# A change to a kernel

A Trainium2 kernel in Tile for eight cores. Each change is traced through the code before it is run; then its result is given, and at the end why.

## The inputs

From the reference program:

~~~python
kernel_name = 'mk_perceiver_d1_seqx_r4_670a15'
~~~

The reference program's inputs, by name, type and shape, before any split over the cores:

~~~text
x: bfloat16 [4, 256, 256]
ctx_1024: bfloat16 [4, 4096, 256]
L0_xattn_w1_w: bfloat16 [256, 256]
L0_xattn_w1_b: bfloat16 [256]
L0_xattn_w2_w: bfloat16 [256, 512]
L0_xattn_w2_b: bfloat16 [256]
L0_attn_q_w: bfloat16 [256, 256]
L0_attn_q_b: bfloat16 [256]
L0_attn_k_w: bfloat16 [256, 256]
L0_attn_k_b: bfloat16 [256]
L0_attn_v_w: bfloat16 [256, 256]
L0_attn_v_b: bfloat16 [256]
L0_attn_o_w: bfloat16 [256, 256]
L0_attn_o_b: bfloat16 [256]
L0_ffn_gate_w: bfloat16 [8, 256]
L0_ffn_wg: bfloat16 [8, 1024, 256]
L0_ffn_wu: bfloat16 [8, 1024, 256]
L0_ffn_wd: bfloat16 [8, 256, 1024]
~~~

## The kernel

This version passes the check below.

~~~python
import ml_dtypes
import numpy as np
from concourse import bass, mybir
from concourse.replica_groups import get_hbm_peer
BF = mybir.dt.bfloat16
F32 = mybir.dt.float32
I32 = mybir.dt.int32
ACTF = mybir.ActivationFunctionType
OP = mybir.AluOpType
AX = mybir.AxisListType
GROUPS = [list(range(8))]
NEG = -1.0e30
CAP = 64
def input_shard_spec():
    pair = ("core_a", "core_b")
    return {
        "x": (pair, None, None),
        "ctx_1024": (pair, "hbm", None),
    }
def kernel(tc, ins, outs):
    nc = tc.nc
    PE = nc.tensor
    V = nc.vector
    A = nc.scalar
    G = nc.gpsimd
    ident_np = np.eye(128, dtype=np.float32)
    tri_np = np.triu(np.ones((128, 128), np.float32), 1)
    iota_np = np.tile(np.arange(1, 129, dtype=np.float32)[None, :], (128, 1))
    parity = (np.arange(128) // 16) % 2
    par_np = np.stack([1 - parity, parity], axis=1).astype(np.float32)
    const_np = np.concatenate([ident_np, tri_np, iota_np, par_np], axis=1).astype(ml_dtypes.bfloat16)
    q = np.arange(128) % 64
    blk = np.arange(128) // 64
    k = np.arange(128)
    ok = (k[None, :] >= q[:, None]) & (k[None, :] <= q[:, None] + 64)
    first = ok & ((blk[:, None] == 1) | (k[None, :] >= 64))
    mask_np = np.where(np.stack([first, ok]), 0.0, NEG).astype(ml_dtypes.bfloat16)
    const_d = nc.inline_tensor(const_np, name="const_tab")
    mask_d = nc.inline_tensor(mask_np, name="mask_tab")
    with (
        tc.tile_pool(name="sb", bufs=1) as sb,
        tc.tile_pool(name="wk", bufs=2) as wk,
        tc.tile_pool(name="pT", bufs=1, space=bass.MemoryType.PSUM) as pT,
    ):
        def T(shape, dt, name):
            return sb.tile(shape, dt, name=name)
        ring = {"lo": 0, "hi": 2}
        def bank(i, name):
            return pT.tile([128, 512], F32, name=name, tag=f"b{i}")
        def ps2(name="s"):
            ring["lo"] = (ring["lo"] + 1) % 4
            return bank((ring["lo"] + 3) % 4, name)
        def ps(name="m"):
            ring["hi"] = (ring["hi"] + 1) % 4
            return bank(4 + (ring["hi"] + 3) % 4, name)
        def pt(name="t"):
            return ps(name)[:].bitcast(BF)
        wgT = T([128, 2, 1024], BF, "wgT")
        wuT = T([128, 2, 1024], BF, "wuT")
        wdT = T([128, 8, 256], BF, "wdT")
        cst = T([128, 386], BF, "cst")
        x_bf = T([128, 2, 256], BF, "x_bf")
        x_all = T([128, 2, 256], BF, "x_all")
        ctx = T([128, 16, 256], BF, "ctx")
        w1n = T([128, 2, 256], BF, "w1n")
        w1T = T([128, 2, 256], BF, "w1T")
        ctxT = T([128, 2, 2048], BF, "ctxT")
        w2T = T([128, 4, 256], BF, "w2T")
        wT = {nm: T([128, 2, 256], BF, "wT_" + nm) for nm in ("q", "k", "v", "o")}
        mask = T([128, 128], BF, "mask")
        wgn = T([128, 8, 256], BF, "wgn")
        wun = T([128, 8, 256], BF, "wun")
        wdn = T([128, 2, 1024], BF, "wdn")
        wsrc = {nm: ins[f"L0_ffn_{nm}"] for nm in ("wg", "wu", "wd")}
        xin = ins["x"][0]
        csrc = ins["ctx_1024"][0]
        cnat = csrc.rearrange("(n p) d -> p n d", p=128)
        def expert_view(nm, e):
            return wsrc[nm][bass.ds(e, 1), :, :].rearrange("a (n p) d -> p (a n) d", p=128)
        with tc.manual_schedule(engines={mybir.EngineType.SP, mybir.EngineType.Activation}):
            nc.sync.dma_start(out=x_all[:], in_=xin.rearrange("(n p) d -> p n d", p=128))
            A.dma_start(out=cst[:], in_=const_d[:, :])
            nc.sync.dma_start(out=w1n[:], in_=ins["L0_xattn_w1_w"].rearrange("(n p) d -> p n d", p=128))
            for i in range(2):
                nc.sync.dma_start_transpose(out=ctxT[:, :, 1024 * i : 1024 * i + 1024], in_=csrc[1024 * i : 1024 * i + 1024, :])
            for i in range(2):
                nc.sync.dma_start(out=ctx[:, 8 * i : 8 * i + 8, :], in_=cnat[:, 8 * i : 8 * i + 8, :])
            nc.sync.dma_start_transpose(out=w2T[:], in_=ins["L0_xattn_w2_w"][:, :])
            for nm in ("q", "k", "v", "o"):
                nc.sync.dma_start_transpose(out=wT[nm][:], in_=ins[f"L0_attn_{nm}_w"][:, :])
            pid = nc.sync.partition_id()
            half = pid % 2
            nc.sync.dma_start(out=mask[:], in_=mask_d[bass.ds(half, 1), :, :].rearrange("a p k -> (a p) k"))
            nc.sync.dma_start(out=wgn[:], in_=expert_view("wg", pid))
            A.preload_act_table_set("natural_log_exp_and_others")
        b1r = T([2, 128], BF, "b1r")
        G.dma_start(out=b1r[:], in_=ins["L0_xattn_w1_b"].rearrange("(n p) -> n p", p=128))
        brow = T([8, 128], BF, "brow")
        b2r = T([1, 256], BF, "b2r")
        obr = T([1, 256], BF, "obr")
        gaten = T([8, 256], BF, "gaten")
        wno = T([128, 2, 256], BF, "wno")
        G.dma_start(out=gaten[:], in_=ins["L0_ffn_gate_w"][:, :])
        for r, nm in ((0, "v"), (2, "q"), (4, "k"), (6, "o")):
            G.dma_start(out=brow[r : r + 2, :], in_=ins[f"L0_attn_{nm}_b"].rearrange("(n p) -> n p", p=128))
        G.dma_start(out=b2r[:], in_=ins["L0_xattn_w2_b"].rearrange("(a n) -> a n", a=1))
        G.dma_start(out=obr[:], in_=ins["L0_attn_o_b"].rearrange("(a n) -> a n", a=1))
        G.dma_start(out=wno[:], in_=ins["L0_attn_o_w"].rearrange("(n p) d -> p n d", p=128))
        ident = cst[:, 0:128]
        tri = cst[:, 128:256]
        iota = cst[:, 256:384]
        ones = T([128, 128], BF, "ones")
        V.memset(ones[:], 1.0)
        one = ones[0:1, :]
        zero = T([128, 512], BF, "zero")
        V.memset(zero[:], 0.0)
        epsb = T([128, 1], F32, "epsb")
        V.memset(epsb[:], 1e-5)
        def tr(dst, src):
            PE.transpose(dst, src, ident[0 : src.shape[0], 0 : src.shape[0]])
        def warm(n, b):
            p = bank(b, "warm")
            for _ in range(n):
                PE.matmul(p[:, 0:512], lhsT=zero[:, 0:128], rhs=zero[:], start=True, stop=True)
        def stats(src, nm):
            st = wk.tile([128, 6], F32, name="st" + nm)
            V.bn_stats(out=st[:], in_=src)
            return st, wk.tile([128, 2], F32, name="mv" + nm), wk.tile([128, 1], F32, name="rs" + nm)
        def inv_std(mv, rs):
            A.activation(rs[:], mv[:, 1:2], ACTF.Ln, bias=epsb[:, 0:1])
            A.activation(rs[:], rs[:], ACTF.Exp, scale=-0.5)
            return mv, rs
        def rstd(src, nm):
            st, mv, rs = stats(src, nm)
            V.bn_aggr(out=mv[:], in_=st[:])
            return inv_std(mv, rs)
        def layernorm(src, dst, nm):
            mv, rs = rstd(src, nm)
            V.tensor_scalar(dst, src, mv[:, 0:1], rs[:, 0:1], OP.subtract, OP.mult)
        h1 = T([128, 2, 256], BF, "h1")
        b1c = T([128, 2], F32, "b1c")
        b1s = T([128, 2], F32, "b1s")
        h1T = T([128, 2, 256], BF, "h1T")
        bfT = T([128, 2, 256], BF, "bfT")
        negm = T([128, 2, 2], F32, "negm")
        ssum = T([128, 2, 2, 2], F32, "ssum")
        negM = T([128, 2], F32, "negM")
        av = T([128, 2, 2], F32, "av")
        cv = T([128, 2, 2], F32, "cv")
        stot = T([128, 2], F32, "stot")
        rtot = T([128, 2], F32, "rtot")
        lse = T([128, 2], F32, "lse")
        own = T([128, 2], F32, "own")
        zA = T([128, 130], F32, "zA")
        zB = T([128, 128], F32, "zB")
        rA = T([128, 130], F32, "rA")
        rB = T([128, 128], F32, "rB")
        zs = {1: zA[:].bitcast(BF)[:, 0:256], 0: zB[:].bitcast(BF)}
        zr = {0: rA[:].bitcast(BF)[:, 0:256], 1: rB[:].bitcast(BF)}
        units = [(1, 0), (1, 1), (0, 0), (0, 1)]
        cps, sps, pr, ptp, prT, ozp, oTt, z0 = {}, {}, {}, {}, {}, {}, {}, {}
        def s_mm(u, c):
            t, kh = units[u]
            sps[u, c] = bank(2 * (u % 2) + c, "s")
            for dc in range(2):
                k0 = 1024 * kh + 512 * c
                PE.matmul(sps[u, c][:], lhsT=bfT[:, dc, t * 128 : t * 128 + 128], rhs=ctxT[:, dc, k0 : k0 + 512], start=dc == 0, stop=dc == 1)
        cm = {}
        def s_max(u, c):
            t, kh = units[u]
            cm[u, c] = wk.tile([128, 1], F32, name=f"cm{c}")
            V.tensor_reduce(cm[u, c][:], sps[u, c][:], AX.X, OP.max, negate=True)
            if c == 1:
                V.tensor_tensor(negm[:, t, kh : kh + 1], cm[u, 0][:], cm[u, 1][:], OP.min)
        def s_exp(u, c):
            t, kh = units[u]
            pr[u, c] = wk.tile([128, 4, 128], BF, name=f"pr{c}")
            A.activation(
                pr[u, c][:].rearrange("p a b -> p (a b)"), sps[u, c][:], ACTF.Exp,
                bias=negm[:, t, kh : kh + 1], accum_out=ssum[:, t, kh, c : c + 1],
            )
        def stats_max(t):
            V.tensor_tensor(negM[:, t : t + 1], negm[:, t, 0:1], negm[:, t, 1:2], OP.min)
            A.activation(av[:, t, :], negm[:, t, :], ACTF.Exp, bias=negM[:, t : t + 1], scale=-1.0)
        def stats_sum(t):
            V.tensor_mul(ssum[:, t], av[:, t, :].unsqueeze(2).to_broadcast([128, 2, 2]), ssum[:, t])
            V.tensor_reduce(stot[:, t : t + 1], ssum[:, t].rearrange("p a b -> p (a b)"), AX.X, OP.add)
        def stats_log(t):
            A.activation(lse[:, t : t + 1], stot[:, t : t + 1], ACTF.Ln)
        def stats_end(t):
            V.reciprocal(rtot[:, t : t + 1], stot[:, t : t + 1])
            V.tensor_scalar_mul(cv[:, t, :], av[:, t, :], rtot[:, t : t + 1])
        def stats_lse(t):
            V.tensor_sub(zA[:, 129 - t : 130 - t], lse[:, t : t + 1], negM[:, t : t + 1])
        def pt_mm(u, c):
            ptp[u, c] = bank(4 + c, "pp")[:].bitcast(BF)
            for j in range(4):
                tr(ptp[u, c][:, j * 128 : j * 128 + 128], pr[u, c][:, j, :])
        def pt_cp(u, c, op):
            prT[u, c] = wk.tile([128, 4, 128], BF, name=f"prT{c}")
            op(prT[u, c][:].rearrange("p a b -> p (a b)"), ptp[u, c][:, 0:512])
        def o_mm(u, dcs=(0, 1)):
            t, kh = units[u]
            if 0 in dcs:
                ozp[u] = bank((6, 7, 6, 2)[u], "oz")
            for dc in dcs:
                for j in range(8):
                    PE.matmul(ozp[u][:, dc * 128 : dc * 128 + 128], lhsT=ctx[:, 8 * kh + j, dc * 128 : dc * 128 + 128], rhs=prT[u, j // 4][:, j % 4, :], start=j == 0, stop=j == 7)
        def o_cp(u, op):
            oTt[u] = wk.tile([128, 2, 128], BF, name="oT")
            op(oTt[u][:].rearrange("p a b -> p (a b)"), ozp[u][:, 0:256])
        def z_mm(u):
            for dc in range(2):
                PE.matmul(ozp[u][:, 256:512], lhsT=oTt[u][:, dc, :], rhs=w2T[:, 2 + dc, :], start=dc == 0, stop=dc == 1)
        def z_out(u):
            t, kh = units[u]
            if kh == 0:
                z0[t] = wk.tile([128, 256], F32, name="z0")
                A.mul(z0[t][:], ozp[u][:, 256:512], cv[:, t, 0:1])
            else:
                V.scalar_tensor_tensor(zs[t], ozp[u][:, 256:512], cv[:, t, 1:2], z0[t][:], OP.mult, OP.add)
        def send(dst, src, stream):
            with tc.collective(replica_groups=GROUPS, shared_outs=[dst[:]], sems=1, stream=stream) as cc:
                (recv,) = cc.sems
                for arm in tc.SwitchCoreId(engines=[mybir.EngineType.Pool], n=128):
                    peer = get_hbm_peer(arm.pa)
                    cc.remote_dma(
                        dst[:], src[:], remote_sem=recv, pid=peer.peer_pid,
                        routing_id=peer.peer_routing_id, dma_engine_mask=peer.peer_dma_mask,
                    )
                cc.wait_inc(recv, 16, acquire=[dst[:]])
        gT = T([128, 2, 8], BF, "gT")
        pm = T([128, 2], F32, "pm")
        bcol = T([128, 8], F32, "bcol")
        bvb = T([128, 8], BF, "bvb")
        bqm = T([128, 2], F32, "bqm")
        obr2 = T([1, 256], BF, "obr2")
        cb = T([128, 2], F32, "cb")
        wp = T([128, 2], F32, "wp")
        wo = T([128, 2], F32, "wo")
        dg = T([128, 3, 128], BF, "dg")
        x1 = T([128, 2, 256], BF, "x1")
        h2 = T([128, 2, 256], BF, "h2")
        h2o = T([128, 2, 128], BF, "h2o")
        h2p = T([128, 2, 64], BF, "h2p")
        QT = T([128, 2, 2, 128], BF, "QT")
        KT = T([128, 2, 192], BF, "KT")
        Va = T([128, 2, 16, 32], BF, "Va")
        G.memset(Va[:], 1.0)
        nm4 = [T([128, 4], BF, f"nm4_{j}") for j in range(4)]
        Pw = [T([128, 4, 128], BF, f"Pw{j}") for j in range(4)]
        PwT = [T([128, 4, 128], BF, f"PwT{j}") for j in range(4)]
        rec = T([128, 16, 1], F32, "rec")
        att = T([128, 16, 16], BF, "att")
        attT = T([128, 2, 128], BF, "attT")
        x2 = T([128, 256], BF, "x2")
        x1T = T([128, 2, 128], BF, "x1T")
        wog = T([128, 2, 2, 8], BF, "wog")
        rowg = T([1, 2, 8], BF, "rowg")
        h3 = T([128, 256], BF, "h3")
        top = T([128, 8], F32, "top")
        sel = T([128, 8], BF, "sel")
        pos = T([128, 8], F32, "pos")
        S0 = [T([128, 4, CAP], BF, f"S0{i}") for i in range(2)]
        nv1 = T([128, 1], F32, "nv1")
        ew = T([128, 8], F32, "ew")
        den = T([128, 1], F32, "den")
        wgt = T([128, 8], F32, "wgt")
        wov = T([128, 8], F32, "wov")
        cntf = T([1, 1], F32, "cntf")
        cnti = T([1, 1], I32, "cnti")
        W0 = T([128, 4, 8, 16], BF, "W0")
        W0T = T([128, 4, 128], BF, "W0T")
        xs = [T([128, 8, CAP], BF, f"xs{i}") for i in range(2)]
        xe = [T([128, 8, CAP], BF, f"xe{i}") for i in range(2)]
        ye = T([128, 4, 256], BF, "ye")
        allr = T([128, 8, 256], BF, "allr")
        gsum = T([8, 1], F32, "gsum")
        gcen = T([8, 256], BF, "gcen")
        gscr = T([8, 256], BF, "gscr")
        def part_mm(k, raw, p):
            src, m = raw[k // 2], k % 2
            for i in range(8):
                if k < 4:
                    tr(p[:, i * 128 : i * 128 + 128], src[:, i, m * 128 : m * 128 + 128])
                else:
                    tr(p[:, i * 128 : i * 128 + 128], src[:, i % 2, (4 * m + i // 2) * 128 : (4 * m + i // 2) * 128 + 128])
        def part_cp(k, dst, p, h, op):
            out, m = dst[k // 2], k % 2
            view = out[:, m, 512 * h : 512 * h + 512] if k < 4 else out[:, 4 * m + 2 * h : 4 * m + 2 * h + 2, :].rearrange("p a b -> p (a b)")
            op(view, p[:, 512 * h : 512 * h + 512])
        eps = {}
        def e_mm(k, b):
            eps[k] = bank(b, "ep")[:].bitcast(BF)
            part_mm(k, (wgn, wun, wdn), eps[k])
        def e_cp(k, h, op):
            part_cp(k, (wgT, wuT, wdT), eps[k], h, op)
        basep = {}
        def make_base(t):
            basep[t] = bank(t, "bs")
            PE.matmul(basep[t][:, 0:256], lhsT=one, rhs=b2r[:], start=True, stop=False)
            PE.matmul(basep[t][:, 0:256], lhsT=ident, rhs=x_bf[:, t, :], start=False, stop=False)
            for dc in range(2):
                PE.matmul(basep[t][:, 0:256], lhsT=h1T[:, dc, t * 128 : t * 128 + 128], rhs=w2T[:, dc, :], start=False, stop=False)
        DV, AC = V.tensor_copy, A.copy
        eng = mybir.EngineType
        with tc.manual_schedule(engines={eng.PE, eng.Activation, eng.DVE}):
            G.tensor_scalar(pm[:], cst[:, 384:386], 0.25, None, OP.mult)
            warm(6, 0)
            vhalf = V.partition_id() % 2
            xd = {0: x_all[:, bass.ds(vhalf, 1), :].rearrange("p a d -> p (a d)"), 1: x_all[:, bass.ds(1 - vhalf, 1), :].rearrange("p a d -> p (a d)")}
            wtr = bank(3, "w1t")[:].bitcast(BF)
            for dc in range(2):
                for n in range(2):
                    tr(wtr[:, dc * 256 + n * 128 : dc * 256 + n * 128 + 128], w1n[:, n, dc * 128 : dc * 128 + 128])
            ln = {1: rstd(xd[1], "a1")}
            A.copy(w1T[:].rearrange("p a b -> p (a b)"), wtr[:, 0:512])
            ln[0] = rstd(xd[0], "a0")
            def h1_out(t):
                V.tensor_scalar(h1[:, t, :], xd[t], ln[t][0][:, 0:1], ln[t][1][:, 0:1], OP.subtract, OP.mult)
            h1_out(1)
            hp, bp = {}, {}
            def bf_tr(t):
                hp[t] = bank(7 - t, "hp")[:].bitcast(BF)
                for dc in range(2):
                    tr(hp[t][:, dc * 128 : dc * 128 + 128], h1[:, t, dc * 128 : dc * 128 + 128])
            def bf_cp(t):
                DV(h1T[:, :, t * 128 : t * 128 + 128], hp[t][:, 0:256].rearrange("p (a b) -> p a b", a=2))
            def bf_mm(t):
                bp[t] = bank(5 - t, "bp")
                for kc in range(2):
                    for dc in range(2):
                        PE.matmul(bp[t][:, kc * 128 : kc * 128 + 128], lhsT=w1T[:, dc, kc * 128 : kc * 128 + 128], rhs=h1T[:, dc, t * 128 : t * 128 + 128], start=dc == 0, stop=dc == 1)
            def bf_out(t):
                for kc in range(2):
                    V.tensor_scalar(bfT[:, kc, t * 128 : t * 128 + 128], bp[t][:, kc * 128 : kc * 128 + 128], b1c[:, kc : kc + 1], 1.0 / 16.0, OP.add, OP.mult)
            A.activation(gscr[:], gaten[:], ACTF.Copy, scale=-1.0 / 256.0, accum_out=gsum[:])
            A.activation(gcen[:], gaten[:], ACTF.Identity, bias=gsum[:, 0:1])
            bf_tr(1)
            tr(hp[1][:, 512:514], b1r[:])
            warm(1, 0)
            bf_cp(1)
            DV(b1c[:], hp[1][:, 512:514])
            V.tensor_scalar_mul(b1s[:], b1c[:], 1.0 / 16.0)
            h1_out(0)
            bf_mm(1)
            bf_tr(0)
            bf_out(1)
            bf_cp(0)
            for t in range(2):
                DV(x_bf[:, t, :], xd[t])
            s_mm(0, 0)
            s_mm(0, 1)
            s_max(0, 0)
            bf_mm(0)
            gcp = bank(6, "gp")[:].bitcast(BF)
            for dc in range(2):
                tr(gcp[:, dc * 8 : 8 + dc * 8], gcen[:, dc * 128 : dc * 128 + 128])
            tr(gcp[:, 16:24], brow[:])
            for kc in range(2):
                A.activation(bfT[:, kc, 0:128], bp[0][:, kc * 128 : kc * 128 + 128], ACTF.Identity, bias=b1s[:, kc : kc + 1], scale=1.0 / 16.0)
            s_max(0, 1)
            s_mm(1, 0)
            s_mm(1, 1)
            s_exp(0, 0)
            s_exp(0, 1)
            A.copy(gT[:].rearrange("p a b -> p (a b)"), gcp[:, 0:16])
            A.copy(bcol[:], gcp[:, 16:24])
            A.copy(bvb[:], gcp[:, 16:24])
            s_max(1, 0)
            s_max(1, 1)
            s_mm(2, 0)
            pt_mm(0, 0)
            s_mm(2, 1)
            pt_mm(0, 1)
            pt_cp(0, 0, DV)
            s_max(2, 0)
            s_exp(1, 0)
            s_exp(1, 1)
            stats_max(1)
            pt_cp(0, 1, DV)
            s_max(2, 1)
            s_mm(3, 0)
            pt_mm(1, 0)
            s_mm(3, 1)
            pt_mm(1, 1)
            o_mm(0)
            s_exp(2, 0)
            s_exp(2, 1)
            pt_cp(1, 0, DV)
            s_max(3, 0)
            s_max(3, 1)
            pt_cp(1, 1, DV)
            o_cp(0, AC)
            make_base(0)
            for buf in (rA[0:1, 0:1], rB[0:1, 0:1], xe[0][0:1, 0, 0:1], xe[1][0:1, 0, 0:1]):
                G.tensor_copy(buf, negm[0:1, 0, 0:1])
            G.tensor_copy(ye[0:1, :, 0], negm[0:1, 0, 0:1].to_broadcast([1, 4]))
            G.tensor_copy(allr[:, 0, 0:1], negm[:, 0, 0:1])
            stats_sum(1)
            stats_max(0)
            z_mm(0)
            pt_mm(2, 0)
            pt_mm(2, 1)
            o_mm(1)
            s_exp(3, 0)
            stats_log(1)
            s_exp(3, 1)
            pt_cp(2, 0, DV)
            pt_cp(2, 1, DV)
            stats_end(1)
            stats_sum(0)
            z_out(0)
            stats_log(0)
            pt_mm(3, 0)
            pt_mm(3, 1)
            o_cp(1, DV)
            stats_lse(1)
            stats_lse(0)
            z_mm(1)
            pt_cp(3, 0, DV)
            z_out(1)
            pt_cp(3, 1, DV)
            stats_end(0)
            send(rA, zA, "pairA")
            for t in range(2):
                V.tensor_sub(own[:, t : t + 1], lse[:, t : t + 1], negM[:, t : t + 1])
            o_mm(2)
            o_cp(2, AC)
            o_mm(3, (0,))
            z_mm(2)
            o_mm(3, (1,))
            z_out(2)
            V.tensor_sub(cb[:], own[:], rA[:, 128:130])
            A.activation(cb[:], cb[:], ACTF.Exp)
            o_cp(3, AC)
            make_base(1)
            z_mm(3)
            V.tensor_scalar(wp[:], cb[:], 1.0e30, 1.0, OP.min, OP.add)
            V.reciprocal(wp[:], wp[:])
            V.tensor_scalar_mul(dg[:, 0, :], ident, wp[:, 0:1])
            A.mul(dg[:, 2, :], ident, wp[:, 1:2])
            V.tensor_scalar(wo[:], wp[:], -1.0, 1.0, OP.mult, OP.add)
            z_out(3)
            send(rB, zB, "pairB")
            for nm, dst in (("wu", wun), ("wd", wdn)):
                G.tensor_copy(dst[0:1, 0, 0:1], rB[0:1, 0:1])
                nc.sync.dma_start(out=dst[:], in_=expert_view(nm, pid))
            A.mul(dg[:, 1, :], ident, wo[:, 1:2])
            PE.matmul(basep[0][:, 0:256], lhsT=dg[:, 0, :], rhs=zr[0], start=False, stop=True)
            PE.matmul(basep[1][:, 0:256], lhsT=dg[:, 1, :], rhs=zs[1], start=False, stop=False)
            rp = bank(7, "rp")
            for dc in range(2):
                for oc in range(2):
                    PE.matmul(rp[:, 256 + dc * 8 : 264 + dc * 8], lhsT=wno[:, oc, dc * 128 : dc * 128 + 128], rhs=gT[:, oc, :], start=oc == 0, stop=oc == 1)
            for dc in range(2):
                PE.matmul(rp[0:1, 0:256], lhsT=bvb[:, dc : dc + 1], rhs=wT["o"][:, dc, :], start=dc == 0, stop=False)
            PE.matmul(rp[0:1, 0:256], lhsT=one[:, 0:1], rhs=obr[:], start=False, stop=True)
            wogp = rp[:, 256:272].rearrange("p (a b) -> p a b", a=2)
            PE.matmul(basep[1][:, 0:256], lhsT=dg[:, 2, :], rhs=zr[1], start=False, stop=True)
            A.copy(wog[:, 0], wogp)
            A.copy(obr2[:], rp[0:1, 0:256])
            sb_ = []
            def w_mask():
                sb_.append(bank((3, 4, 5, 2)[len(sb_)], "sw")[:])
                PE.matmul(sb_[-1], lhsT=ident, rhs=mask[:].unsqueeze(1).to_broadcast([128, 4, 128]), start=True, stop=True)
            w_mask()
            w_mask()
            V.scalar_tensor_tensor(x1[:, 0, :], zs[0], wo[:, 0:1], basep[0][:, 0:256], OP.mult, OP.add)
            ln = {0: rstd(x1[:, 0, :], "b0")}
            ln[1] = rstd(basep[1][:, 0:256], "b1")
            V.tensor_scalar(h2[:, 0, :], x1[:, 0, :], ln[0][0][:, 0:1], ln[0][1][:, 0:1], OP.subtract, OP.mult)
            V.tensor_sub(wog[:, 1], wogp, wog[:, 0])
            V.tensor_scalar_mul(bqm[:], pm[:], bcol[:, 3:4])
            xp = bank(0, "xp")[:].bitcast(BF)
            for dc in range(2):
                tr(xp[:, dc * 128 : dc * 128 + 128], x1[:, 0, dc * 128 : dc * 128 + 128])
            e_mm(0, 5)
            hp = bank(6, "hp")[:].bitcast(BF)
            for dc in range(2):
                tr(hp[:, dc * 128 : dc * 128 + 128], h2[:, 0, dc * 128 : dc * 128 + 128])
            A.copy(h2o[:].rearrange("p a b -> p (a b)"), hp[:, 0:256])
            kp1 = bank(2, "kp")
            rg = kp1[:, 256:264]
            for dc in range(2):
                PE.matmul(rg[0:1], lhsT=bvb[:, 6 + dc : 7 + dc], rhs=gT[:, dc, :], start=dc == 0, stop=False)
            for dc in range(2):
                for hl in range(2):
                    PE.matmul(rg[0:1], lhsT=bvb[:, dc : dc + 1], rhs=wog[:, hl, dc, :], start=False, stop=dc + hl == 2)
            A.copy(rowg[:, 0], rg[0:1])
            V.tensor_scalar(h2[:, 1, :], basep[1][:, 0:256], ln[1][0][:, 0:1], ln[1][1][:, 0:1], OP.subtract, OP.mult)
            V.tensor_sub(rowg[:, 1], rg[0:1], rowg[:, 0])
            qp = [bank((7, 1)[c], "qp") for c in range(2)]
            def q_mm(c):
                for dc in range(2):
                    PE.matmul(qp[c][:, 0:128], lhsT=wT["q"][:, dc, c * 128 : c * 128 + 128], rhs=h2o[:, dc, :], start=dc == 0, stop=dc == 1)
            q_mm(0)
            for dc in range(2):
                tr(xp[:, 256 + dc * 128 : 384 + dc * 128], h2[:, 1, dc * 128 : dc * 128 + 128])
            q_mm(1)
            A.copy(x1T[:].rearrange("p a b -> p (a b)"), xp[:, 0:256])
            V.tensor_copy(h2p[:], xp[:, 256:512].rearrange("p (a b) -> p a b", a=2)[:, :, 64:128])
            vp = bank(6, "vp")
            for dc in range(2):
                PE.matmul(vp[:, 256:512], lhsT=h2o[:, dc, :], rhs=wT["v"][:, dc, :], start=dc == 0, stop=dc == 1)
            kp = [bank(0, "kp"), kp1]
            for c in (1, 0):
                for a, b, src in ((64, 192, h2o), (0, 64, h2p)):
                    for dc in range(2):
                        PE.matmul(kp[c][:, a:b], lhsT=wT["k"][:, dc, c * 128 : c * 128 + 128], rhs=src[:, dc, :], start=dc == 0, stop=dc == 1)
            for e in range(2):
                V.tensor_scalar(QT[:, 0, e, :], qp[0][:, 0:128], bcol[:, 2:3], pm[:, e : e + 1], OP.add, OP.mult)
                A.activation(QT[:, 1, e, :], qp[1][:, 0:128], ACTF.Identity, bias=bqm[:, e : e + 1], scale=pm[:, e : e + 1])
            V.tensor_scalar_add(KT[:, 0, :], kp[0][:, 0:192], bcol[:, 4:5])
            A.activation(KT[:, 1, :], kp[1][:, 0:192], ACTF.Identity, bias=bcol[:, 5:6])
            for r0, src in ((0, h2p[:]), (64, h2o[:, :, 0:64])):
                for dc in range(2):
                    PE.matmul(vp[r0 : r0 + 64, 0:256], lhsT=src[:, dc, :], rhs=wT["v"][:, dc, :], start=dc == 0, stop=dc == 1)
            def w_score(j):
                for c in range(2):
                    for e in range(2):
                        for sq in range(2):
                            PE.matmul(
                                sb_[j][sq * 64 : sq * 64 + 64, (2 * c + e) * 128 : (2 * c + e) * 128 + 128],
                                lhsT=QT[32 * j : 32 * j + 32, c, e, sq * 64 : sq * 64 + 64],
                                rhs=KT[32 * j : 32 * j + 32, c, sq * 64 : sq * 64 + 128],
                                start=False, stop=True, skip_group_check=True,
                            )
            for sq in range(2):
                A.copy(Va[:, sq, :, 0:16], vp[:, sq * 256 : sq * 256 + 256].rearrange("p (h d) -> p h d", d=16))
            e_cp(0, 0, DV)
            e_cp(0, 1, DV)
            w_score(0)
            w_score(1)
            w_mask()
            w_score(2)
            w_mask()
            w_score(3)
            def w_sub(j):
                PE.matmul(sb_[j], lhsT=ident, rhs=nm4[j][:].unsqueeze(2).to_broadcast([128, 4, 128]), start=False, stop=True, skip_group_check=True)
            def w_max(j):
                V.tensor_reduce(nm4[j][:], sb_[j].rearrange("p (g n) -> p g n", g=4), AX.X, OP.max, negate=True)
            def w_exp(j):
                A.activation(Pw[j][:].rearrange("p a b -> p (a b)"), sb_[j], ACTF.Exp)
            def w_tr(j, b, op):
                p = bank(b, "wpt")[:].bitcast(BF)
                for g in range(4):
                    tr(p[:, g * 128 : g * 128 + 128], Pw[j][:, g, :])
                op(PwT[j][:].rearrange("p a b -> p (a b)"), p[:, 0:512])
            def w_pv(j):
                for g in range(4):
                    hd = 8 * (g // 2) + 2 * j + g % 2
                    for sq in range(2):
                        PE.matmul(po[sq * 64 : sq * 64 + 64, hd, 0:17], lhsT=PwT[j][:, g, sq * 64 : sq * 64 + 64], rhs=Va[:, sq, hd, 0:17], start=True, stop=True)
            for j in range(4):
                w_max(j)
            e_mm(1, 7)
            w_sub(0)
            e_cp(1, 0, AC)
            w_exp(0)
            px = bank(6, "px")
            PE.matmul(px[:, 0:256], lhsT=ident, rhs=x1[:, 0, :], start=True, stop=False)
            PE.matmul(px[:, 0:256], lhsT=one, rhs=obr2[:], start=False, stop=False)
            w_sub(1)
            w_exp(1)
            w_sub(2)
            w_exp(2)
            w_tr(0, 0, V.tensor_copy)
            w_sub(3)
            w_exp(3)
            e_cp(1, 1, DV)
            w_tr(1, 1, V.tensor_copy)
            po = bank(7, "pw")[:].rearrange("p (h d) -> p h d", d=32)
            w_pv(0)
            w_tr(2, 0, V.tensor_copy)
            w_pv(1)
            w_tr(3, 1, V.tensor_copy)
            pl = bank(3, "pl")
            for dc in range(2):
                PE.matmul(pl[:, 0:8], lhsT=x1T[:, dc, :], rhs=gT[:, dc, :], start=dc == 0, stop=False)
            for hl in range(2):
                PE.matmul(pl[:, 0:8], lhsT=one, rhs=rowg[:, hl, :], start=False, stop=False)
            w_pv(2)
            w_pv(3)
            e_mm(2, 4)
            e_cp(2, 0, AC)
            e_cp(2, 1, AC)
            e_mm(3, 5)
            V.reciprocal(rec[:], po[:, :, 16:17])
            V.tensor_mul(att[:], po[:, :, 0:16], rec[:].to_broadcast([128, 16, 16]))
            ap_ = bank(0, "ap")[:].bitcast(BF)
            for dc in range(2):
                tr(ap_[:, dc * 128 : dc * 128 + 128], att[:].rearrange("p h d -> p (h d)")[:, dc * 128 : dc * 128 + 128])
            V.tensor_copy(attT[:].rearrange("p a b -> p (a b)"), ap_[:, 0:256])
            warm(1, 2)
            for dc in range(2):
                for hl in range(2):
                    PE.matmul(pl[:, 0:8], lhsT=attT[:, dc, :], rhs=wog[:, hl, dc, :], start=False, stop=dc + hl == 2)
            for dc in range(2):
                PE.matmul(px[:, 0:256], lhsT=attT[:, dc, :], rhs=wT["o"][:, dc, :], start=False, stop=dc == 1)
            V.max(out=top[:], in_=pl[:, 0:8])
            V.tensor_scalar(sel[:], pl[:, 0:8], top[:, 1:2], None, OP.is_ge)
            pc = bank(7, "pc")
            PE.matmul(pc[:, 0:8], lhsT=tri, rhs=sel[:], start=True, stop=True)
            st3, mv3, rs3 = stats(px[:, 0:256], "c")
            A.copy(x2[:], px[:, 0:256])
            V.bn_aggr(out=mv3[:], in_=st3[:])
            ln3 = inv_std(mv3, rs3)
            e_cp(3, 0, AC)
            e_cp(3, 1, AC)
            e_mm(4, 4)
            warm(2, 2)
            V.scalar_tensor_tensor(pos[:], pc[:, 0:8], 1.0, sel[:], OP.add, OP.mult)
            dp = {(hc, hh): bank((0, 1, 6, 5)[2 * hh + hc], "dp") for hh in range(2) for hc in range(2)}
            def slots(hh):
                V.tensor_tensor(
                    S0[hh][:], iota[:, 0:CAP].unsqueeze(1).to_broadcast([128, 4, CAP]),
                    pos[:, 4 * hh : 4 * hh + 4].unsqueeze(2).to_broadcast([128, 4, CAP]), OP.is_equal,
                )
            e_cp(4, 0, AC)
            slots(0)
            V.tensor_scalar(h3[:], x2[:], ln3[0][:, 0:1], ln3[1][:, 0:1], OP.subtract, OP.mult)
            slots(1)
            for hh in range(2):
                for hc in range(2):
                    PE.matmul(dp[hc, hh][:, 0:256], lhsT=h3[:, hc * 128 : hc * 128 + 128], rhs=S0[hh][:].rearrange("p e s -> p (e s)"), start=True, stop=True)
            for hc in range(2):
                for hh in range(2):
                    (V.tensor_copy, A.copy)[hh](xs[hc][:, 4 * hh : 4 * hh + 4, :].rearrange("p e s -> p (e s)"), dp[hc, hh][:, 0:256])
            PE.matmul(pc[0:1, 16:24], lhsT=ones[:, 0:1], rhs=sel[:], start=True, stop=True)
            V.tensor_scalar(nv1[:], top[:, 0:1], ln3[1][:, 0:1], -1.0, OP.mult, OP.mult)
            A.activation(ew[:], pl[:, 0:8], ACTF.Exp, bias=nv1[:, 0:1], scale=ln3[1][:, 0:1])
            A.preload_act_table_set("silu_and_others")
            e_cp(4, 1, AC)
            e_mm(5, 2)
            e_cp(5, 0, V.tensor_copy)
            e_cp(5, 1, V.tensor_copy)
            warm(1, 0)
            V.tensor_reduce(cntf[:], pc[0:1, 16:24], AX.X, OP.max)
            V.tensor_copy(cnti[:], cntf[:])
            V.tensor_mul(wgt[:], ew[:], sel[:])
            V.tensor_reduce(den[:], wgt[:], AX.X, OP.add)
            V.reciprocal(den[:], den[:])
            V.tensor_scalar_mul(wgt[:], wgt[:], den[:, 0:1])
            V.tensor_scalar(wov[:], pos[:], float(CAP), None, OP.is_gt)
            V.tensor_mul(wov[:], wov[:], wgt[:])
            for hh in range(2):
                V.tensor_mul(
                    W0[:, :, 4 * hh : 4 * hh + 4, :].rearrange("p c e s -> p e c s"), S0[hh][:].rearrange("p e (c s) -> p e c s", s=16),
                    wgt[:, 4 * hh : 4 * hh + 4].unsqueeze(2).unsqueeze(3).to_broadcast([128, 4, 4, 16]),
                )
        for hc in range(2):
            with tc.collective(replica_groups=GROUPS, shared_outs=[xe[hc][:]], sems=1, stream=f"disp{hc}") as cc:
                (recv,) = cc.sems
                inc = cc.remote_dma_broadcast_einops(xe[hc][:], xs[hc][:], remote_sem=recv, rearrange="R p S f -> S p R f")
                cc.wait_inc(recv, inc, acquire=[xe[hc][:]])
        hid = T([128, 8, 512], BF, "hid")
        with tc.manual_schedule(engines={eng.PE, eng.Activation, eng.DVE}):
            for ic in range(8):
                pg, pu = (ps2("g")[:], ps2("u")[:]) if ic % 2 == 0 else (ps("g")[:], ps("u")[:])
                order = [(hc, i) for hc in range(2) for i in range(2)] if ic == 0 else [(hc, i) for i in range(2) for hc in range(2)]
                for hc, i in order:
                    w, dst = ((wgT, pg), (wuT, pu))[i]
                    PE.matmul(dst, lhsT=w[:, hc, ic * 128 : ic * 128 + 128], rhs=xe[hc][:].rearrange("p r (c s) -> p c r s", s=16), start=hc == 0, stop=hc == 1)
                sg = wk.tile([128, 512], BF, name="sg")
                A.activation(sg[:], pg, ACTF.Silu)
                V.tensor_mul(hid[:, ic, :], sg[:], pu)
        ys = T([128, 4, 256], BF, "ys")
        with tc.manual_schedule(engines={eng.PE, eng.Activation, eng.DVE}):
            for c in range(4):
                p = ps()
                for ic in range(8):
                    PE.matmul(p[:, 0:256], lhsT=hid[:, ic, 128 * c : 128 * c + 128], rhs=wdT[:, ic, :], start=ic == 0, stop=ic == 7)
                (V.tensor_copy, A.copy, A.copy, V.tensor_copy)[c](ys[:, c, :], p[:, 0:256])
            wtp = bank(0, "t")[:].bitcast(BF)
            for c in range(4):
                tr(wtp[:, c * 128 : c * 128 + 128], W0[:, c].rearrange("p e s -> p (e s)"))
            A.copy(W0T[:].rearrange("p a b -> p (a b)"), wtp[:, 0:512])
        fp = [bank(1 + h, "fin") for h in range(2)]
        for k, (a, b) in enumerate(((0, 2), (2, 3), (3, 4))):
            part = ye[:, a:b, :]
            with tc.collective(replica_groups=GROUPS, shared_outs=[part], sems=1, stream=f"ret{k}") as cc:
                (recv,) = cc.sems
                inc = cc.remote_dma_broadcast_einops(part, ys[:, a:b, :], remote_sem=recv, rearrange="R (S p) c f -> S (R p) c f")
                cc.wait_inc(recv, inc, acquire=[part])
        cnt = nc.values_load(cnti[0:1, 0:1], engines=[eng.PE, eng.Activation, eng.DVE, eng.SP, eng.Pool], min_val=0, max_val=128)
        with tc.If(cnt > CAP):
            h3T2 = T([128, 2, 128], BF, "h3T2")
            acc = T([128, 256], F32, "acc")
            V.tensor_copy(acc[:], x2[:])
            p = pt()
            for dc in range(2):
                tr(p[:, dc * 128 : dc * 128 + 128], h3[:, dc * 128 : dc * 128 + 128])
            V.tensor_copy(h3T2[:].rearrange("p a b -> p (a b)"), p[:, 0:256])
            with tc.For_i(0, 8, 1) as e:
                raw = {}
                for nm, shape in (("wg", [128, 8, 256]), ("wu", [128, 8, 256]), ("wd", [128, 2, 1024])):
                    raw[nm] = wk.tile(shape, BF, name="raw_" + nm)
                    nc.sync.dma_start(out=raw[nm][:], in_=expert_view(nm, e))
                gt = wk.tile([128, 2, 1024], BF, name="ov_g")
                ut = wk.tile([128, 2, 1024], BF, name="ov_u")
                dt_ = wk.tile([128, 8, 256], BF, name="ov_d")
                for k in range(6):
                    p = pt("ep")
                    part_mm(k, (raw["wg"], raw["wu"], raw["wd"]), p)
                    part_cp(k, (gt, ut, dt_), p, 0, V.tensor_copy)
                    part_cp(k, (gt, ut, dt_), p, 1, A.copy)
                hd_ = wk.tile([128, 8, 128], BF, name="ov_h")
                for ic in range(8):
                    pg, pu = ps("g"), ps("u")
                    for w, dst in ((gt, pg), (ut, pu)):
                        for hc in range(2):
                            PE.matmul(dst[:, 0:128], lhsT=w[:, hc, ic * 128 : ic * 128 + 128], rhs=h3T2[:, hc, :], start=hc == 0, stop=hc == 1)
                    sg = wk.tile([128, 128], BF, name="ov_s")
                    A.activation(sg[:], pg[:, 0:128], ACTF.Silu)
                    V.tensor_mul(hd_[:, ic, :], sg[:], pu[:, 0:128])
                p = ps()
                for ic in range(8):
                    PE.matmul(p[:, 0:256], lhsT=hd_[:, ic, :], rhs=dt_[:, ic, :], start=ic == 0, stop=ic == 7)
                V.scalar_tensor_tensor(acc[:], p[:, 0:256], wov[:, bass.ds(e, 1)], acc[:], OP.mult, OP.add)
            V.tensor_copy(x2[:], acc[:])
        fin = T([128, 256], BF, "fin")
        with tc.manual_schedule(engines={eng.PE, eng.Activation, eng.DVE}):
            for h in range(2):
                PE.matmul(fp[h][:, 0:128], lhsT=ident, rhs=x2[:, 128 * h : 128 * h + 128], start=True, stop=False)
            for c in range(4):
                for h in range(2):
                    PE.matmul(fp[h][:, 0:128], lhsT=W0T[:, c, :], rhs=ye[:, c, 128 * h : 128 * h + 128], start=False, stop=c == 3)
            V.tensor_copy(fin[:, 0:128], fp[0][:, 0:128])
            A.copy(fin[:, 128:256], fp[1][:, 0:128])
        osrc = outs[0][:, :, :].flatten().rearrange("(r p f) -> p r f", r=8, p=128)
        parts = []
        for k, (a, b) in enumerate(((0, 32), (32, 64), (64, 96), (96, 128))):
            part = allr[a:b]
            with tc.collective(replica_groups=GROUPS, shared_outs=[part], sems=1, stream=f"gath{k}") as cc:
                (recv,) = cc.sems
                inc = cc.remote_dma_broadcast_einops(part, fin[a:b, :], remote_sem=recv, repeat="R p f -> S p R f")
                cc.wait_inc(recv, inc, acquire=[part])
            parts.append((a, b, part))
        with tc.manual_schedule(engines={eng.SP}):
            for a, b, part in parts:
                nc.sync.dma_start(out=osrc[a:b], in_=part)
~~~

## The check

Each version is built for the chip and then run in the instruction-level simulator with its race detector on. The run must end, and the outputs must be finite and agree with the reference within bounds. A version can fail by a data race, a semaphore race, a deadlock, NaN or inf, wrong values, a read of memory that it has not written, or a refusal by the build. The simulator fills memory that was never written with NaN and refuses most reads of bytes that still belong to an earlier tile. Tile gives a tile its slot at its first write; tiles of one tag take their slots in the order in which the code first writes them, while other ready work may be reordered; a deadlock over slots is found when the kernel is built. The race detector takes semaphore waits and drains, with what follows from them, as order. Queue order serves between TensorE's matmuls and transposes, except in the row-tile case below; on another engine it does not order a compute instruction's write after an earlier compute instruction's read, whatever the distance. It also counts as data races, when nothing orders them, two engines on one PSUM bank and 32-partition quadrant, reads included; two matmuls from different row tiles of one tiling mode into one bank and quadrant; and two Pool instructions in which different Q7 cores both read or both write the same 16 partitions, the cores being counted from each operand's start partition. A wait on an engine's compute instruction covers its earlier compute instructions. Most reads of SBUF or PSUM bytes last written under another tensor's name are refused, padding included.

## Change 1, to the kernel above

~~~diff
--- before.py
+++ after.py
@@ -472,11 +472,10 @@
             V.tensor_scalar(h2[:, 0, :], x1[:, 0, :], ln[0][0][:, 0:1], ln[0][1][:, 0:1], OP.subtract, OP.mult)
             V.tensor_sub(wog[:, 1], wogp, wog[:, 0])
             V.tensor_scalar_mul(bqm[:], pm[:], bcol[:, 3:4])
-            xp = bank(0, "xp")[:].bitcast(BF)
-            for dc in range(2):
-                tr(xp[:, dc * 128 : dc * 128 + 128], x1[:, 0, dc * 128 : dc * 128 + 128])
+            hp = bank(6, "hp")[:].bitcast(BF)
+            for dc in range(2):
+                tr(hp[:, 256 + dc * 128 : 384 + dc * 128], x1[:, 0, dc * 128 : dc * 128 + 128])
             e_mm(0, 5)
-            hp = bank(6, "hp")[:].bitcast(BF)
             for dc in range(2):
                 tr(hp[:, dc * 128 : dc * 128 + 128], h2[:, 0, dc * 128 : dc * 128 + 128])
             A.copy(h2o[:].rearrange("p a b -> p (a b)"), hp[:, 0:256])
@@ -488,6 +487,7 @@
                 for hl in range(2):
                     PE.matmul(rg[0:1], lhsT=bvb[:, dc : dc + 1], rhs=wog[:, hl, dc, :], start=False, stop=dc + hl == 2)
             A.copy(rowg[:, 0], rg[0:1])
+            A.copy(x1T[:].rearrange("p a b -> p (a b)"), hp[:, 256:512])
             V.tensor_scalar(h2[:, 1, :], basep[1][:, 0:256], ln[1][0][:, 0:1], ln[1][1][:, 0:1], OP.subtract, OP.mult)
             V.tensor_sub(rowg[:, 1], rg[0:1], rowg[:, 0])
             qp = [bank((7, 1)[c], "qp") for c in range(2)]
@@ -495,11 +495,11 @@
                 for dc in range(2):
                     PE.matmul(qp[c][:, 0:128], lhsT=wT["q"][:, dc, c * 128 : c * 128 + 128], rhs=h2o[:, dc, :], start=dc == 0, stop=dc == 1)
             q_mm(0)
-            for dc in range(2):
-                tr(xp[:, 256 + dc * 128 : 384 + dc * 128], h2[:, 1, dc * 128 : dc * 128 + 128])
+            xp = bank(0, "xp")[:].bitcast(BF)
+            for dc in range(2):
+                tr(xp[:, dc * 128 : dc * 128 + 128], h2[:, 1, dc * 128 : dc * 128 + 128])
             q_mm(1)
-            A.copy(x1T[:].rearrange("p a b -> p (a b)"), xp[:, 0:256])
-            V.tensor_copy(h2p[:], xp[:, 256:512].rearrange("p (a b) -> p a b", a=2)[:, :, 64:128])
+            V.tensor_copy(h2p[:], xp[:, 0:256].rearrange("p (a b) -> p a b", a=2)[:, :, 64:128])
             vp = bank(6, "vp")
             for dc in range(2):
                 PE.matmul(vp[:, 256:512], lhsT=h2o[:, dc, :], rhs=wT["v"][:, dc, :], start=dc == 0, stop=dc == 1)
@@ -529,7 +529,7 @@
             for sq in range(2):
                 A.copy(Va[:, sq, :, 0:16], vp[:, sq * 256 : sq * 256 + 256].rearrange("p (h d) -> p h d", d=16))
             e_cp(0, 0, DV)
-            e_cp(0, 1, DV)
+            e_cp(0, 1, AC)
             w_score(0)
             w_score(1)
             w_mask()
@@ -554,45 +554,46 @@
                         PE.matmul(po[sq * 64 : sq * 64 + 64, hd, 0:17], lhsT=PwT[j][:, g, sq * 64 : sq * 64 + 64], rhs=Va[:, sq, hd, 0:17], start=True, stop=True)
             for j in range(4):
                 w_max(j)
-            e_mm(1, 7)
             w_sub(0)
-            e_cp(1, 0, AC)
             w_exp(0)
             px = bank(6, "px")
             PE.matmul(px[:, 0:256], lhsT=ident, rhs=x1[:, 0, :], start=True, stop=False)
             PE.matmul(px[:, 0:256], lhsT=one, rhs=obr2[:], start=False, stop=False)
             w_sub(1)
             w_exp(1)
+            w_tr(0, 0, V.tensor_copy)
             w_sub(2)
             w_exp(2)
-            w_tr(0, 0, V.tensor_copy)
+            w_tr(1, 1, V.tensor_copy)
             w_sub(3)
             w_exp(3)
-            e_cp(1, 1, DV)
-            w_tr(1, 1, V.tensor_copy)
             po = bank(7, "pw")[:].rearrange("p (h d) -> p h d", d=32)
             w_pv(0)
             w_tr(2, 0, V.tensor_copy)
             w_pv(1)
-            w_tr(3, 1, V.tensor_copy)
             pl = bank(3, "pl")
             for dc in range(2):
                 PE.matmul(pl[:, 0:8], lhsT=x1T[:, dc, :], rhs=gT[:, dc, :], start=dc == 0, stop=False)
             for hl in range(2):
                 PE.matmul(pl[:, 0:8], lhsT=one, rhs=rowg[:, hl, :], start=False, stop=False)
+            w_tr(3, 1, V.tensor_copy)
             w_pv(2)
+            e_mm(1, 4)
+            e_cp(1, 0, AC)
+            e_cp(1, 1, AC)
             w_pv(3)
-            e_mm(2, 4)
+            e_mm(2, 5)
             e_cp(2, 0, AC)
             e_cp(2, 1, AC)
-            e_mm(3, 5)
+            e_mm(3, 2)
+            e_cp(3, 0, AC)
             V.reciprocal(rec[:], po[:, :, 16:17])
             V.tensor_mul(att[:], po[:, :, 0:16], rec[:].to_broadcast([128, 16, 16]))
             ap_ = bank(0, "ap")[:].bitcast(BF)
             for dc in range(2):
                 tr(ap_[:, dc * 128 : dc * 128 + 128], att[:].rearrange("p h d -> p (h d)")[:, dc * 128 : dc * 128 + 128])
             V.tensor_copy(attT[:].rearrange("p a b -> p (a b)"), ap_[:, 0:256])
-            warm(1, 2)
+            warm(1, 1)
             for dc in range(2):
                 for hl in range(2):
                     PE.matmul(pl[:, 0:8], lhsT=attT[:, dc, :], rhs=wog[:, hl, dc, :], start=False, stop=dc + hl == 2)
@@ -603,13 +604,12 @@
             pc = bank(7, "pc")
             PE.matmul(pc[:, 0:8], lhsT=tri, rhs=sel[:], start=True, stop=True)
             st3, mv3, rs3 = stats(px[:, 0:256], "c")
+            V.bn_aggr(out=mv3[:], in_=st3[:])
             A.copy(x2[:], px[:, 0:256])
-            V.bn_aggr(out=mv3[:], in_=st3[:])
             ln3 = inv_std(mv3, rs3)
-            e_cp(3, 0, AC)
             e_cp(3, 1, AC)
             e_mm(4, 4)
-            warm(2, 2)
+            warm(2, 1)
             V.scalar_tensor_tensor(pos[:], pc[:, 0:8], 1.0, sel[:], OP.add, OP.mult)
             dp = {(hc, hh): bank((0, 1, 6, 5)[2 * hh + hc], "dp") for hh in range(2) for hc in range(2)}
             def slots(hh):
@@ -617,12 +617,11 @@
                     S0[hh][:], iota[:, 0:CAP].unsqueeze(1).to_broadcast([128, 4, CAP]),
                     pos[:, 4 * hh : 4 * hh + 4].unsqueeze(2).to_broadcast([128, 4, CAP]), OP.is_equal,
                 )
-            e_cp(4, 0, AC)
             slots(0)
+            slots(1)
             V.tensor_scalar(h3[:], x2[:], ln3[0][:, 0:1], ln3[1][:, 0:1], OP.subtract, OP.mult)
-            slots(1)
-            for hh in range(2):
-                for hc in range(2):
+            for hc in range(2):
+                for hh in range(2):
                     PE.matmul(dp[hc, hh][:, 0:256], lhsT=h3[:, hc * 128 : hc * 128 + 128], rhs=S0[hh][:].rearrange("p e s -> p (e s)"), start=True, stop=True)
             for hc in range(2):
                 for hh in range(2):
@@ -631,18 +630,19 @@
             V.tensor_scalar(nv1[:], top[:, 0:1], ln3[1][:, 0:1], -1.0, OP.mult, OP.mult)
             A.activation(ew[:], pl[:, 0:8], ACTF.Exp, bias=nv1[:, 0:1], scale=ln3[1][:, 0:1])
             A.preload_act_table_set("silu_and_others")
-            e_cp(4, 1, AC)
             e_mm(5, 2)
-            e_cp(5, 0, V.tensor_copy)
-            e_cp(5, 1, V.tensor_copy)
             warm(1, 0)
+            e_cp(4, 0, DV)
             V.tensor_reduce(cntf[:], pc[0:1, 16:24], AX.X, OP.max)
+            e_cp(4, 1, DV)
+            V.tensor_mul(wgt[:], ew[:], sel[:])
             V.tensor_copy(cnti[:], cntf[:])
-            V.tensor_mul(wgt[:], ew[:], sel[:])
+            V.tensor_scalar(wov[:], pos[:], float(CAP), None, OP.is_gt)
             V.tensor_reduce(den[:], wgt[:], AX.X, OP.add)
+            e_cp(5, 0, DV)
             V.reciprocal(den[:], den[:])
+            e_cp(5, 1, DV)
             V.tensor_scalar_mul(wgt[:], wgt[:], den[:, 0:1])
-            V.tensor_scalar(wov[:], pos[:], float(CAP), None, OP.is_gt)
             V.tensor_mul(wov[:], wov[:], wgt[:])
             for hh in range(2):
                 V.tensor_mul(
~~~

### Trace

1. Hunks in order.
(a) `hp` on bank 6 is now made before `e_mm(0, 5)` and takes the `x1` transposes in columns 256:512; the old early `xp` on bank 0 goes.
(b) `A.copy(x1T...)` moves up and reads `hp[:, 256:512]`.
(c) `xp` on bank 0 is made after `q_mm(0)` and holds only the second `h2` half, in columns 0:256.
(d) `e_cp(0, 1)` goes from DVE to Activation.
(e) The window loop: `e_mm(1, 7)` becomes `e_mm(1, 4)` after `w_pv(2)`; `w_tr(0, 0)`, `w_tr(1, 1)` move up and `w_tr(3, 1)` moves below the first `pl` matmuls; `e_mm(2, 4)` becomes bank 5; `e_mm(3, 5)` becomes bank 2; `warm(1, 2)` becomes bank 1.
(f) `bn_aggr` precedes the `x2` copy; `e_cp(3, 0)` moves up; `warm(2, 2)` becomes bank 1.
(g) `e_cp(4, 0)` is removed there, `slots(1)` precedes `h3`, and the `dp` loop has `hc` outside.
(h) `e_cp(4, *)` go to DVE, interleaved with `e_cp(5, *)` and the weight arithmetic.

2. Hunk (a), bank 6. The earlier tile of tag `b6` is `ozp[2]`, since `(6, 7, 6, 2)[2]` is 6. Its last reader is `z_out(2)`: unit 2 is `(0, 0)`, so `A.mul(z0[t][:], ozp[u][:, 256:512], ...)`, far above and ahead of the `basep` closing matmuls. For bank 6 the new first write waits only for that. In bf16 the bank has 1024 columns, so 256:512 is in bounds. `hp` was a dict for `bf_tr`, but every call of `bf_tr` is over, and the old text rebound the name too.

3. Do the two pairs of transposes into `hp` disturb one another? By the Trainium skill on PSUM, a 2-byte transpose clears the bank's written bits but overwrites only its words, in pairs. Starts 256, 384, 0 and 128 are even and counts are 128, so every pair is an aligned word. Nothing accumulates in this tile. Both groups come out whole.

4. Hunk (b). `x1T` is `[128, 2, 128]`, 256 columns, and the copy reads 256: dc 0 from 256:384, dc 1 from 384:512. Its one reader is the `pl` matmul `lhsT=x1T[:, dc, :]`, later in the text, so the values arrive unchanged. Next tile of tag `b6` is `vp`, first written by `PE.matmul(vp[:, 256:512], lhsT=h2o...)`, textually after the copy. Could this be a cycle? Activation runs `h2o`, `rowg[:, 0]`, `x1T`; the `rowg` copy needs the `rg` matmuls, which stand before `q_mm(0)` and so before `vp` on PE. No wait runs backwards.

5. Hunk (c), bank 0. The earlier tile is `basep[0]`, last read by `V.scalar_tensor_tensor(x1[:, 0, :], ...)`. `xp` is first written after `q_mm(0)` by transposes of `h2[:, 1]`, which DVE has produced from `basep[1]`. The read is `xp[:, 0:256]...[:, :, 64:128]`, exactly the two written blocks. The next tile, `kp[0] = bank(0, "kp")`, has its first write in the `k` matmuls for c = 0, below the `h2p` copy. Columns 256:512 of `xp` are now read by nobody. `qp[1]` on bank 1 is first written in `q_mm(1)`, after the last `basep[1]` read.

6. Hunk (d). Bank 5 is read by DVE in `e_cp(0, 0, DV)` and Activation in `e_cp(0, 1, AC)`. Is that a two-engine bank conflict? Both go through one tile, `eps[0]`; Tile orders two engines on one bank within a tensor, and inserts the semaphore. The outputs are `wgT[:, 0, 0:512]` and `512:1024`. The third `w_mask` takes bank 5 after both copies; Activation reaches its copy after the two `Va` copies, whose `vp` matmuls are already above on PE. The later start=True mask resets the bits for `w_score(2)`.

7. Hunk (e), score chain. Banks of `sb_` are 3, 4, 5, 2. PE order: sub0, px, sub1, tr0, sub2, tr1, sub3, pv0, tr2, pv1, pl, tr3, pv2. tr0 needs `Pw[0]` from `w_exp(0)`, which needs only sub0; tr1 needs `w_exp(1)`, after sub1. DVE has w_max 0..3, then copies 0, 1, 2, 3 in PE's order. tr2 on bank 0 waits for copy 0, tr3 on bank 1 for copy 1. Bank 0 before tr0 held `kp[0]` (read into `KT`), and bank 1 held `qp[1]` (read into `QT`); both reads are above. Acyclic.

8. Bank 7: with `e_mm(1, 7)` gone, `po` follows `qp[0]`, last read by the `QT[:, 0, e, :]` tensor_scalar. `w_pv` writes with start=True singly, so no bits are inherited. Columns read are 0:17 of each head, all written by w_pv(0..3) before `rec`.

9. Weight transposes. Bank 4: `sb_[1]`, last read `w_exp(1)`, then `e_mm(1, 4)`, copies `e_cp(1, 0/1, AC)`, then `e_mm(4, 4)`. Bank 5: `sb_[2]`, last read `w_exp(2)`, then `e_mm(2, 5)`, copies, then `dp[1, 1]`. Bank 2: `sb_[3]`, last read `w_exp(3)`, then `e_mm(3, 2)`, read by `e_cp(3, 0)` and `e_cp(3, 1)`, then `e_mm(5, 2)`. The danger is a writer of bank 2 between: the old `warm(1, 2)` and `warm(2, 2)` would stand before `e_cp(3, 1)` in the text, but both now name bank 1.

10. Bank 1: tr3's tile is read by its DVE copy; then `warm(1, 1)`, `warm(2, 1)`, and `dp[1, 0]` (index 1, bank 1). The warm tiles have no reader, and `attT` lies behind the tr3 copy on DVE. No open tile is overwritten.

11. The open `pl` group on bank 3 and `px` on bank 6 span these moves. Their bits can be cleared only by a start in those banks; e_mm uses 4, 5, 2, w_tr uses 0, 1, warm uses 1. The partial sums survive.

12. Hunk (f). `bn_aggr` reads `st3`, made by the preceding `stats`; the `x2` copy and `bn_stats` both read `px`, one tile and thus ordered. `inv_std` has its inputs. `e_cp(3, 1)` waits for an already issued `e_mm(3, 2)`; `e_mm(5, 2)` waits for that copy, whose Activation predecessors (`x2`, `rs3`) need only earlier PE work.

13. Hunk (g). `slots` uses `pos` and `iota`; `h3` uses `x2`, `ln3`; no dependence between. New `dp` order visits banks 0, 6, 1, 5, each start and stop in one matmul. Bank 0 was `ap_`, read into `attT`; bank 6 was `px`, read into `x2` and `st3`.

14. Hunk (h). `e_cp(4, *)` on DVE read bank 4, whose next claimant is the later `ps` ring; `wdT` rows 0:2, 2:4, then 4:6, 6:8 are all written before the down matmul. `wgt = ew*sel` precedes the `den` reduce, then the reciprocal, the scale, and `wov *= wgt`; `wov` from `pos` precedes its product. `cnti` still follows `cntf`. PE issues `e_mm(5, 2)` and `warm(1, 0)` earlier than those DVE copies; bank 0's `dp[0, 0]` is read by the `xs` copy above `warm`.

15. Weighing: all six `e_mm` keep two copies, every bank hand-over has its old reader above the new writer, and operand kinds are unchanged. The riskiest access is `e_cp(3, 1)`, long after `e_mm(3, 2)`, closed by `warm(1, 1)` and `warm(2, 1)` leaving bank 2 alone. The forecast is a pass.

Verdict before the run: it passes the check (chance of passing: 91 in 100).

### Result

The version passed the check.

## Why change 1 passed

A near version deadlocked:

~~~text
concourse.bass_interp.DeadlockException: Deadlock detected!
Tile warm_1080 (needed by I-1081, InstMatmult from kernel.py::124) is waiting for a slot of tag 'b2' of pool 'pT' (bufs=1); all of that tag's slots are held by ep_1064.
If the tiles on a line above must be live at the same time, raise bufs= for their tag or give some of them another tag.
Core 0, ins I-1082, InstMatmult from kernel.py::599 deadlocked waiting for instruction I-1081, InstMatmult from kernel.py::124 to start in instruction I-1082
Core 0, ins I-1083, InstMatmult from kernel.py::599 deadlocked waiting for instruction I-1082, InstMatmult from kernel.py::599 to start in instruction I-1083
[cut]
~~~

From that version to this one:

~~~diff
--- before.py
+++ after.py
@@ -594,5 +594,5 @@
                 tr(ap_[:, dc * 128 : dc * 128 + 128], att[:].rearrange("p h d -> p (h d)")[:, dc * 128 : dc * 128 + 128])
             V.tensor_copy(attT[:].rearrange("p a b -> p (a b)"), ap_[:, 0:256])
-            warm(1, 2)
+            warm(1, 1)
             for dc in range(2):
                 for hl in range(2):
@@ -610,5 +610,5 @@
             e_cp(3, 1, AC)
             e_mm(4, 4)
-            warm(2, 2)
+            warm(2, 1)
             V.scalar_tensor_tensor(pos[:], pc[:, 0:8], 1.0, sel[:], OP.add, OP.mult)
             dp = {(hc, hh): bank((0, 1, 6, 5)[2 * hh + hc], "dp") for hh in range(2) for hc in range(2)}
~~~

The weak place is bank 2. `e_mm(3, 2)` now takes the only slot of tag `b2` (bufs=1), and the slot stays held until both `e_cp(3, 0, AC)` and `e_cp(3, 1, AC)` have read it. The second copy stands on Activation behind `A.copy(x2[:], px[:, 0:256])`, which needs the last `px` matmuls, and those follow the first of the two changed warm calls on PE.

With `warm(1, 2)` that closes a ring: warm waits for `e_cp(3, 1)`, that for the `x2` copy, that for the `px` matmuls, and those, in PE order, for warm. The near version's message shows the PE side: `warm_1080` waits for `b2`, held by `ep_1064`, and I-1082 and I-1083 queue behind I-1081. The Activation side is not in the printed part of the message and comes from the code; `ep_1064` is `eps[3]`, since `e_mm(3, 2)` makes the only `ep` tile of tag `b2` before that point.

`warm(1, 1)` breaks the ring. The earlier tile of `b1` there belongs to `w_tr(3, 1, V.tensor_copy)`, and its DVE copy needs only transposes already issued on PE. In the kernel before the change `warm(1, 2)` was safe because `e_mm(3, 5)` used bank 5, and bank 2 held `sb_[3]`, last read by `w_exp(3)`. The deciding rule, one slot per tag with engines in written order, comes from the message and the code.

On a chip. No chip run of this version is shown, and a pass in the simulator leaves that open.

The trace in hindsight. The forecast was right. Steps 9 and 10 decided it: bank 2 is left alone between `e_mm(3, 2)` and its second copy, and bank 1 is free by then. Step 9 is false where it says "the old `warm(1, 2)` and `warm(2, 2)` would stand before `e_cp(3, 1)`": only the first does; the second stands after `e_cp(3, 1, AC)` and `e_mm(4, 4)`. Step 5 is inexact where it calls the `h2p` read "exactly the two written blocks": it reads only columns 64:128 of each block, all of them written. The trace never wrote out the ring through `A.copy(x2[:], ...)`, though step 12 named that copy as a predecessor. The pass settles, for the simulator, the questions of steps 4 and 6 about ordering, and it agrees with step 7. No step rested on left-out lines.

To carry over. When a tile of a one-slot PSUM tag is moved so that one of its readers stays behind later work on another engine, check every write of that tag on PE, throwaway warm matmuls included, that stands before the work this reader waits for.
